# A change to a kernel

A Trainium2 kernel in Tile. Each change is traced through the code before it is run; then its result is given, and at the end why.

## The inputs

The reference program's inputs, by name, type and shape:

~~~text
x: float32 [64, 256, 256]
adj: float32 [256, 256]
L0_gnn_W1: float32 [512, 256]
L0_gnn_b1: float32 [256]
L0_gnn_W2: float32 [256, 1]
L0_gnn_b2: float32 [1]
L0_gnn_Wa: float32 [256, 256]
L0_gnn_ba: float32 [256]
L0_gnn_Wm: float32 [256, 256]
L0_gnn_bm: float32 [256]
L0_gnn_beta1: float32 []
L0_gnn_beta2: float32 []
L0_gnn_beta3: float32 []
L1_gnn_W1: float32 [512, 256]
L1_gnn_b1: float32 [256]
L1_gnn_W2: float32 [256, 1]
L1_gnn_b2: float32 [1]
L1_gnn_Wa: float32 [256, 256]
L1_gnn_ba: float32 [256]
L1_gnn_Wm: float32 [256, 256]
L1_gnn_bm: float32 [256]
L1_gnn_beta1: float32 []
L1_gnn_beta2: float32 []
L1_gnn_beta3: float32 []
L2_gnn_W1: float32 [256, 256]
L2_gnn_W2: float32 [256]
L2_gnn_b2: float32 [1]
L2_gnn_bias2: float32 [256]
L3_gnn_W1: float32 [512, 256]
L3_gnn_b1: float32 [256]
L3_gnn_W2: float32 [256, 1]
L3_gnn_b2: float32 [1]
L3_gnn_Wa: float32 [256, 256]
L3_gnn_ba: float32 [256]
L3_gnn_Wm: float32 [256, 256]
L3_gnn_bm: float32 [256]
L3_gnn_beta1: float32 []
L3_gnn_beta2: float32 []
L3_gnn_beta3: float32 []
~~~

## The kernel

This version passes the check below. Parts that the changes do not touch are left out, as marked.

~~~python
from contextlib import ExitStack
import concourse.bass as bass
import concourse.tile as tile
from concourse import mybir
from concourse.masks import make_identity
from concourse._compat import with_exitstack
FP = mybir.dt.float32
I32 = mybir.dt.int32
AF = mybir.ActivationFunctionType
ALU = mybir.AluOpType
AX = mybir.AxisListType
P = 128
B, N, D = 64, 256, 256
GNN = ("L0_gnn_", "L1_gnn_", "L3_gnn_")
LAST = GNN[2]
LEFT = 64
REST, DIAGONAL, BLOCKS = 0, 1, 5
EARLY = slice(0, BLOCKS + 16)
LATE = slice(BLOCKS + 16, BLOCKS + 32)
REST_OF_IT = (99, 99)
FAST = [(k, 0, i) for k in range(2) for i in range(4)] + [(0, 1, 0), (0, 1, 1)]
FETCHED = [(1, 1, i) for i in range(4)] + [(0, 1, 2), (0, 1, 3)]
COPIES = {0: (4, 2, 1, 0), 1: (6, 2, 1, 0), 3: (8, 2, 0, 1)}
FETCH_U = (-1, 0, 1, 2, 3, 4, 5)
FETCH_AHEAD = 3
VEC = {}
for _l in GNN:
    for _n in ("b1", "W2", "ba", "bm"):
        VEC[_l + _n] = len(VEC)
VEC["L2_gnn_W2"] = len(VEC)
SCA = {}
for _l in GNN:
    for _n in ("b2", "beta1", "beta2", "beta3"):
        SCA[_l + _n] = len(SCA)
SCA["L2_gnn_b2"] = len(SCA)
def blk(c):
    return slice(c * P, (c + 1) * P)
def quarter(q):
    return slice(q * 64, (q + 1) * 64)
class Scratch:
    def __init__(self, t):
        self.t, self.used = t, 0
    def tile(self, shape, dtype, name):
        n = 1
        for x in shape[1:]:
            n *= x
        t = self.t[0 : shape[0], self.used : self.used + n]
        self.used += n
        return t if len(shape) == 2 else t.rearrange("p (x y) -> p x y", y=shape[2])
@with_exitstack
def adj_seq_kernel(ctx: ExitStack, tc: tile.TileContext, a: dict, out: bass.AP):
    nc = tc.nc
    mm = nc.tensor.matmul
    const = ctx.enter_context(tc.tile_pool(name="const", bufs=1))
    ident = const.tile([P, P], FP, name="ident")
    make_identity(nc, ident)
    adj = const.tile([P, 2, N], FP, name="adj")
    nc.sync.dma_start(out=adj, in_=a["adj"].rearrange("(c p) v -> p c v", p=P))
    vecs = const.tile([P, len(VEC), 2], FP, name="vecs")
    nc.scalar.dma_start(out=vecs, in_=a["vecs"])
    scas = const.tile([P, len(SCA)], FP, name="scas")
    nc.scalar.dma_start(out=scas, in_=a["scas"].partition_broadcast(P))
    def row(name, source):
        t = const.tile([P, D], FP, name=name)
        nc.scalar.dma_start(out=t, in_=source.partition_broadcast(P))
        return t
    def vec(name, c):
        return vecs[:, VEC[name], c : c + 1]
    def sca(name):
        return scas[:, SCA[name] : SCA[name] + 1]
    bias2 = row("bias2", a["L2_gnn_bias2"])
    w1, wa, wm, b1row, w2row, zbias = {}, {}, {}, {}, {}, {}
    for l in GNN:
        w1[l] = const.tile([P, 2, 2, D], FP, name=l + "w1")
# ... lines 75 to 80 left out
        for kept, n, beta in ((wm, "Wm", "beta3"), (wa, "Wa", "beta2")):
            kept[l] = const.tile([P, 2, D], FP, name=l + n)
            nc.sync.dma_start(out=kept[l], in_=a[l + n].rearrange("(c p) e -> p c e", p=P))
            nc.gpsimd.tensor_scalar(kept[l], kept[l], sca(l + beta), None, ALU.mult)
        zbias[l] = const.tile([P, 2], FP, name=l + "zbias")
        zb = const.tile([P, 2], FP, name=l + "zb")
# ... lines 87 to 92 left out
    for l in GNN:
        halfb2[l] = const.tile([P, 1], FP, name=l + "halfb2")
        nc.vector.tensor_scalar(halfb2[l], sca(l + "b2"), 0.5, None, ALU.mult)
    twob2 = const.tile([P, 1], FP, name="twob2")
    nc.vector.tensor_scalar(twob2, sca("L2_gnn_b2"), 2.0, None, ALU.mult)
    ones = const.tile([P, P], FP, name="ones")
    nc.gpsimd.memset(ones, 1.0)
    w2q = const.tile([P, 2, D + 1], FP, name="w2q")
    nc.sync.dma_start(out=w2q[:, :, 0:D], in_=a["L2_gnn_W1T"].rearrange("(c p) e -> p c e", p=P))
    qb = const.tile([P, 2, P], FP, name="qb")
    halves = (slice(0, 64), slice(64, P))
    def counts(pool, pc):
        mask = pool.tile([P, 2, N], FP, name="mask")
        nc.vector.tensor_scalar(mask, adj, 0.0, None, ALU.not_equal)
        nc.gpsimd.affine_select(
            out=mask, in_=mask, compare_op=ALU.not_equal, fill=0.0, base=0,
            pattern=[[P, 2], [-1, N]], channel_multiplier=1,
        )
        upto = pool.tile([P, 8, 64], FP, name="upto")
        flat = mask.rearrange("p m v -> p (m v)")
        nc.vector.tensor_tensor_scan(upto.rearrange("p s v -> p (s v)"), flat, flat, 0.0, ALU.add, ALU.bypass)
        past = pool.tile([P, 8], FP, name="past")
        nc.vector.memset(past, 0.0)
        nc.vector.tensor_copy(past[:, 1:8], upto[:, 0:7, 63])
        deg = pool.tile([P, 8], FP, name="deg")
        nc.vector.tensor_tensor(deg, upto[:, :, 63], past, ALU.subtract)
        lower = pool.tile([P, P], FP, name="lower")
        same = pool.tile([P, P], FP, name="same")
        other = pool.tile([P, P], FP, name="other")
        for t in (lower, same, other):
            nc.gpsimd.memset(t, 0.0)
        for h in halves:
            nc.gpsimd.affine_select(
                out=lower[h, h], in_=ones[h, h], compare_op=ALU.is_gt, fill=0.0, base=0,
                pattern=[[1, 64]], channel_multiplier=-1,
            )
            nc.gpsimd.tensor_copy(same[h, h], ones[h, h])
        nc.gpsimd.tensor_copy(other[0:1, 64:P], ones[0:1, 64:P])
        t = pc()
        mm(out=t[:, 0:8], lhsT=lower, rhs=deg, start=True, stop=True)
        mm(out=t[:, 8:16], lhsT=same, rhs=deg, start=True, stop=True)
        first = pool.tile([P, 8], FP, name="first")
        nc.vector.tensor_copy(first, t[:, 0:8])
        last = pool.tile([P, 8], FP, name="last")
        nc.vector.tensor_tensor(last, first, deg, ALU.add)
        over = pool.tile([P, 8], FP, name="over")
        nc.vector.tensor_scalar(over, t[:, 8:16], -128.0, 0.0, ALU.add, ALU.max)
        begin = pool.tile([P, 9], FP, name="begin")
        nc.vector.memset(begin, 0.0)
        nc.vector.tensor_tensor_scan(begin[:, 1:9], over, over, 0.0, ALU.add, ALU.bypass)
        t = pc()
        mm(out=t[:, 0:1], lhsT=other, rhs=begin[:, 8:9], start=True, stop=True)
        nc.vector.tensor_scalar(begin, begin, t[:, 0:1], None, ALU.add)
        number = pool.tile([P, 8, 64], FP, name="number")
        shift = pool.tile([P, 8], FP, name="shift")
        nc.vector.tensor_tensor(shift, first, past, ALU.subtract)
        nc.vector.tensor_tensor(number, upto, shift.unsqueeze(2).to_broadcast([P, 8, 64]), ALU.add)
        nc.vector.tensor_tensor(number, number, mask.rearrange("p m (s v) -> p (m s) v", v=64), ALU.mult)
        return first, last, begin, number
    many = const.tile([1, 1], I32, name="many")
    with tc.tile_pool(name="pc", bufs=2, space=bass.MemoryType.PSUM) as pc, tc.tile_pool(name="cnt", bufs=1) as cnt:
        begin = counts(cnt, lambda: pc.tile([P, 16], FP, tag="pc", name="pc"))[2]
        end = pc.tile([1, 1], FP, name="end")
        mm(out=end, lhsT=ident[:, P - 1 : P], rhs=begin[:, 8:9], start=True, stop=True)
        nc.vector.tensor_scalar(many, end, float(LEFT), None, ALU.is_gt)
        bmrow = cnt.tile([P, D], FP, name="bmrow")
        nc.scalar.dma_start(out=bmrow, in_=a["rows"][VEC[LAST + "bm"]].partition_broadcast(P))
        nc.vector.tensor_scalar(zbrow, zbrow, sca(LAST + "beta2"), None, ALU.mult)
        nc.vector.scalar_tensor_tensor(zbrow, bmrow, sca(LAST + "beta3"), zbrow, ALU.mult, ALU.add)
        w2n = cnt.tile([P, 2, D], FP, name="w2n")
        nc.sync.dma_start(out=w2n, in_=a["L2_gnn_W1"].rearrange("(c p) e -> p c e", p=P))
        t = pc.tile([P, 2], FP, name="qt")
        for m in range(2):
            for c in range(2):
                mm(out=t[:, m : m + 1], lhsT=w2n[:, c, blk(m)], rhs=vec("L2_gnn_W2", c), start=c == 0, stop=c == 1)
        nc.vector.tensor_copy(w2q[:, :, D], t)
        for c in range(2):
            nc.vector.tensor_scalar(qb[:, c, :], ones, w2q[:, c, D : D + 1], None, ALU.mult)
    too_many = nc.values_load(
        many, min_val=0, max_val=1, skip_runtime_bounds_check_because="a comparison's result is 0 or 1"
    )
    def open_pools(stack):
        pool = lambda name, bufs, **k: stack.enter_context(tc.tile_pool(name=name, bufs=bufs, **k))
        k = dict(fm=pool("fm", 2), wk=pool("wk", 2), one=pool("one", 1))
        k["ps"] = pool("ps", 5, space=bass.MemoryType.PSUM)
        k["ga"] = pool("ga", 3, space=bass.MemoryType.PSUM)
        return k
    def stages(pools):
        fm, wk, one, ps, ga = (pools[k] for k in ("fm", "wk", "one", "ps", "ga"))
        def psum():
            return ps.tile([P, 2, 256], FP, tag="ps", name="ps")
        def product(o, lhs, rhs):
            for m in range(2):
                for c in range(2):
                    mm(out=o[:, m, :], lhsT=lhs[:, c, blk(m)], rhs=rhs[:, c, :], start=c == 0, stop=c == 1)
        def flip(o, src):
            for m in range(2):
                for c in range(2):
                    nc.tensor.transpose(o[:, m, blk(c)], src[:, c, blk(m)], ident)
        def hT_tile(st):
            return one.tile([P, 2, 2, N], FP, tag="hT" + st["side"], name="hT")
        def h_tile(st, g):
            return fm.tile([P, 2, D], FP, tag=f"h{g}" + st["side"], name=f"h{g}")
        def load(st):
            st["h"] = []
            st["hT"] = hT_tile(st)
            for g in range(2):
                h = h_tile(st, g)
                b = st["b"] + g
                nc.sync.dma_start(out=h, in_=a["x"][bass.ds(b, 1)].rearrange("b (c p) d -> p (b c) d", p=P))
                nc.sync.dma_start(
                    out=st["hT"][:, :, g, :], in_=a["xT"][bass.ds(b, 1)].rearrange("b (c p) n -> p (b c) n", p=P)
                )
                st["h"].append(h)
        def mixed(st, l):
            mT = one.tile([P, 2, 2, N], FP, tag="mT" + st["side"], name="mT")
            for g in range(2):
                t = psum()
                product(t, st["h"][g], adj)
                nc.vector.tensor_tensor(mT[:, :, g, :], t, st["hT"][:, :, g, :], ALU.mult)
                yield 0
            st["mT"] = mT
        def kept(st, l):
            hb = one.tile([P, 2, 2, N], FP, tag="hb", name="hb")
            for i in range(2):
                if l == LAST:
                    for m in range(2):
                        nc.vector.scalar_tensor_tensor(
                            hb[:, i, m, :], st["h"][i][:, m, :], sca(l + "beta1"), zbrow, ALU.mult, ALU.add
                        )
                else:
                    nc.scalar.activation(
                        hb[:, i], st["hT"][:, i], AF.Identity, bias=zbias[l][:, i : i + 1], scale=sca(l + "beta1")
                    )
            return hb
        def finish(st, l):
            sa, mT = st["sa"], st["mT"]
            few_scores = l == GNN[1]
            hb = kept(st, l)
            aT = one.tile([P, 2, 2, N], FP, tag="aT", name="aT")
            for g in range(2):
                t = psum()
                product(t, st["h"][g], sa[:, :, g, :])
                nc.scalar.copy(aT[:, :, g, :], t)
                yield g if few_scores else 1
            if l == LAST:
                for g in range(2):
                    z = psum()
                    for m in range(2):
                        for j, (w, y) in enumerate(((wm[l], mT), (wa[l], aT))):
                            for c in range(2):
                                mm(out=z[:, m, :], lhsT=y[:, c, g, blk(m)], rhs=w[:, c, :],
                                   start=j == 0 and c == 0, stop=j == 1 and c == 1)
                        yield m * (1 + g)
                    o = h_tile(st, g)
                    nc.vector.tensor_tensor(o, hb[:, g], z, ALU.add)
                    nc.sync.dma_start(
                        out=out[bass.ds(st["b"] + g, 1)].rearrange("b (c p) d -> p (b c) d", p=P), in_=o
                    )
                return
            hT = hT_tile(st)
            for m in range(2):
                z = psum()
                for j, (w, y) in enumerate(((wm[l], mT), (wa[l], aT))):
                    for c in range(2):
                        mm(out=z, lhsT=w[:, c, blk(m)], rhs=y[:, c], start=j == 0 and c == 0, stop=j == 1 and c == 1)
                    if j == 0:
                        yield 0
                nc.vector.tensor_tensor(hT[:, m], hb[:, m], z, ALU.add)
                yield m if few_scores else 1 + m
            st["hT"] = hT
            st["h"] = []
            for g in range(2):
                t = psum()
                flip(t, hT[:, :, g, :])
                h = h_tile(st, g)
                nc.scalar.copy(h, t)
                st["h"].append(h)
                yield 0 if few_scores else (1, 1)
        def attention(st):
            hT = st["hT"]
            f, e, eT = [], [], []
            hb = one.tile([P, 2, 2, N], FP, tag="hb", name="hb")
            logits = one.tile([P, 2, 2, N], FP, tag="mT" + st["side"], name="logits")
            own = one.tile([P, 2, 2], FP, tag="own_f", name="own_f")
            rows = psum()
            for c in range(2):
                mm(out=rows, lhsT=qb[:, c, :], rhs=hT[:, c], start=c == 0, stop=c == 1)
            for g in range(2):
                f.append(one.tile([P, 2, D + 2], FP, tag=f"f{g}", name=f"f{g}"))
                nc.gpsimd.memset(f[g][:, :, D + 1 : D + 2], 1.0)
                e.append(one.tile([P, 2, N], FP, tag=f"e{g}", name=f"e{g}"))
                for m in range(2):
                    t = psum().rearrange("p a b -> p (a b)")
                    for c in range(2):
                        mm(out=t[:, 0 : D + 1], lhsT=hT[:, c, g, blk(m)], rhs=w2q[:, c, :], start=c == 0, stop=c == 1)
                    nc.vector.tensor_scalar(own[:, g, m : m + 1], t[:, D : D + 1], twob2, None, ALU.add)
                    nc.scalar.copy(f[g][:, m, 0 : D + 1], t[:, 0 : D + 1])
                    nc.gpsimd.tensor_tensor(hb[:, g, m, :], st["h"][g][:, m, :], bias2, ALU.add)
                    yield 0
                for m in range(2):
                    nc.scalar.activation(
                        logits[:, g, m, :], rows[:, g, :], AF.Identity, bias=own[:, g, m : m + 1]
                    )
            for g in range(2):
                top = one.tile([P, 2], FP, tag=f"top{g}", name="top")
                nc.vector.scalar_tensor_tensor(e[g], logits[:, g], 0.01, logits[:, g], ALU.mult, ALU.max)
                for m in range(2):
                    nc.vector.tensor_tensor_reduce(
# ... lines 302 to 304 left out
                for m in range(2):
                    nc.scalar.activation(
                        e[g][:, m, :], logits[:, g, m, :], AF.Exp, bias=top[:, m : m + 1], scale=-1.0
                    )
                yield 1 + 2 * g
            st["h"], st["hT"] = [], hT_tile(st)
            def flip_h(g):
                t = psum()
                flip(t, st["h"][g])
                nc.scalar.copy(st["hT"][:, :, g, :], t)
            st["flip"] = flip_h
            for g in range(2):
                t = psum()
                flip(t, e[g])
                eT.append(logits[:, g])
                nc.scalar.copy(eT[g], t)
                yield 1
                h = h_tile(st, g)
                for m in range(2):
                    t = psum().rearrange("p a b -> p (a b)")
                    for c in range(2):
                        mm(out=t[:, 0 : D + 2], lhsT=eT[g][:, c, blk(m)], rhs=f[g][:, c, :], start=c == 0, stop=c == 1)
                    r = one.tile([P, 1], FP, tag="r", name="r")
                    nc.vector.reciprocal(r, t[:, D + 1 : D + 2])
                    nc.vector.scalar_tensor_tensor(h[:, m, :], t[:, 0:D], r, hb[:, g, m, :], ALU.mult, ALU.add)
                    if (g, m) == (1, 0):
                        flip_h(0)
                    yield 0
                st["h"].append(h)
        return dict(psum=psum, product=product, load=load, mixed=mixed, finish=finish, attention=attention)
    def few(stack):
        pools = open_pools(stack)
        wk, one, ga = pools["wk"], pools["one"], pools["ga"]
        s = stages(pools)
        psum, mixed, finish, attention, load = (s[k] for k in ("psum", "mixed", "finish", "attention", "load"))
        pick = one.tile([P, 2, 8, P], FP, name="pick")
        gu = one.tile([P, 2, 8, 64], FP, name="gu")
        gva = one.tile([P, 2, 8, 64], FP, name="gva")
        picko = one.tile([P, 4, P], FP, name="picko")
        guo = one.tile([P, 2, P], FP, name="guo")
        gvo = one.tile([P, N], FP, name="gvo")
        ids_u = one.tile([P, len(FETCHED)], I32, name="ids_u")
        ids_v = one.tile([P, len(FETCHED)], I32, name="ids_v")
        left_u = one.tile([P, 1], I32, name="left_u")
        left_v = one.tile([P, 1], I32, name="left_v")
        tables = stack.enter_context(tc.tile_pool(name="tables", bufs=1, space=bass.MemoryType.DRAM))
        diag = one.tile([P, 2, N], FP, name="diag")
        nc.gpsimd.affine_select(
            out=diag, in_=adj, compare_op=ALU.is_equal, fill=0.0, base=0, pattern=[[P, 2], [-1, N]], channel_multiplier=1
        )
        nc.gpsimd.tensor_scalar(diag, diag, 0.5, None, ALU.mult)
        def edges():
            scratch = Scratch(one.tile([P, len(FAST) * 2 * D], FP, tag="preb", name="scratch"))
            flat = lambda: psum().rearrange("p a b -> p (a b)")
            first, last, begin, number = counts(scratch, flat)
            place = scratch.tile([P, P], FP, name="place")
            nc.gpsimd.iota(place, [[1, P]], base=0, channel_multiplier=0, allow_small_or_imprecise_dtypes=True)
            place1 = scratch.tile([P, P], FP, name="place1")
            nc.gpsimd.iota(place1, [[1, P]], base=1, channel_multiplier=0, allow_small_or_imprecise_dtypes=True)
            every = lambda t: t.unsqueeze(1).to_broadcast([P, 8, P])
            each = lambda t, n=P: t.unsqueeze(2).to_broadcast([P, 8, n])
            since = scratch.tile([P, 8, P], FP, name="since")
            until = scratch.tile([P, 8, P], FP, name="until")
            nc.vector.tensor_tensor(since, every(place), each(first), ALU.is_ge)
            nc.vector.tensor_tensor(until, every(place), each(last), ALU.is_lt)
            for k, h in enumerate(halves):
                nc.vector.tensor_tensor(pick[h, k], since[h], until[h], ALU.mult)
            for m in range(2):
                t = psum().rearrange("p a (b e) -> p (a b) e", e=P)
                ms = slice(4 * m, 4 * m + 4)
                for i in range(4):
                    for k, h in enumerate(halves):
                        mm(out=t[halves[1 - k], i, :], lhsT=number[h, 4 * m + i, :], rhs=pick[h, k, 4 * m + i, :],
                           start=True, stop=True)
                for k in range(2):
# ... lines 380 to 383 left out
            lo = scratch.tile([P, 8], FP, name="lo")
            hi = scratch.tile([P, 8], FP, name="hi")
# ... lines 386 to 399 left out
            over = scratch.tile([P, 8, 64], FP, name="over")
# ... lines 401 to 411 left out
            v0 = scratch.tile([P, 4], FP, name="v0")
            nc.gpsimd.iota(v0, [[64, 4]], base=0, channel_multiplier=0, allow_small_or_imprecise_dtypes=True)
            for k, h in enumerate(halves):
                for m in range(2):
# ... lines 416 to 427 left out
                    if here:
                        i, n = here[0][2], len(here)
                        f = FETCHED.index(here[0])
                        for b, x, ids in ((P * m + 64 * k, gu[:, k, ms, :], ids_u), (None, gv, ids_v)):
# ... lines 432 to 435 left out
                            r = scratch.tile([P, 4], FP, name="r")
# ... lines 437 to 449 left out
            gv = scratch.tile([P, N], FP, name="gv")
            nc.scalar.copy(gv, t[:, 2:4, :].rearrange("p a b -> p (a b)"))
            nc.vector.scalar_tensor_tensor(gvo, gv, 0.5, w[:, 0:N], ALU.mult, ALU.mult)
            nodes, y = (since[:, 2 * i : 2 * i + 2, :].rearrange("p a b -> p (a b)") for i in (1, 2))
            nc.gpsimd.iota(nodes, [[1, N]], base=0, channel_multiplier=0, allow_small_or_imprecise_dtypes=True)
            for x, ids in ((guo.rearrange("p a b -> p (a b)"), left_u), (gv, left_v)):
                nc.vector.tensor_tensor(y, x, nodes, ALU.mult)
                r = scratch.tile([P, 1], FP, name="r")
                nc.vector.tensor_reduce(r, y, AX.X, ALU.add)
                for g, h in enumerate(halves):
                    nc.vector.tensor_scalar(ids[h], r[h], 2.0, float(g), ALU.mult, ALU.add)
        def before(st, l):
            hT = st["hT"]
            pu = one.tile([P, 2, 2, D], FP, tag="pu" + st["side"], name="pu")
            pv = one.tile([P, 2, 2, D], FP, tag="pv" + st["side"], name="pv")
            pre = one.tile([P, len(FAST), 2 * D], FP, tag="pre" + st["side"], name="pre")
            flat = lambda t: t.rearrange("p m g d -> p m (g d)")
            order = [(m, g) for m in range(2) for g in range(2)]
            if l == LAST:
                order = [(m, g) for g in range(2) for m in range(2)]
            st["tables"] = [
                tables.tile([N, 2 * D], FP, tag="table" + t + st["side"], name="table" + t) for t in "uv"
            ]
            st["pu"], st["pv"], st["pre"] = pu, pv, pre
            for m, g in order:
                if l == LAST and (m, g) == (1, 0):
                    st["flip"](1)
                t = psum()
                for c in range(2):
                    mm(out=t, lhsT=hT[:, c, g, blk(m)], rhs=w1[l][:, c], start=c == 0, stop=c == 1)
                nc.scalar.copy(pu[:, m, g, :], t[:, 0, :])
                nc.vector.tensor_tensor(pv[:, m, g, :], t[:, 1, :], b1row[l], ALU.add)
                if m == 0:
                    h = halves[0]
                    nc.scalar.copy(pre[h, 0:4, g * D : g * D + D], t[h, 0:1, :].to_broadcast([64, 4, D]))
                if g == 1 and m == 0:
                    for rows, x in zip(st["tables"], (pu, pv)):
                        nc.sync.dma_start(out=rows[blk(m)], in_=flat(x)[:, m])
                if g == 1:
                    rows_v(st, 2 * m, 2, 0)
                yield 1 - m if l != LAST else 0, 1
            for rows, x in zip(st["tables"], (pu, pv)):
                nc.sync.dma_start(out=rows[blk(1)], in_=flat(x)[:, 1])
            yield REST_OF_IT
            yield from mixed(st, l)
        def scores(st, l):
            pu, pv, pre = st["pu"], st["pv"], st["pre"]
            raw = wk.tile([P, LATE.stop], FP, tag="raw", name="raw")
            val = wk.tile([P, LATE.stop], FP, tag="val", name="val")
            rm = one.tile([P, 2, 8, 2, 64], FP, tag="rm", name="rm")
            ro = one.tile([P, N], FP, tag="ro", name="ro")
            st["val"], st["rm"], st["ro"] = val, rm, ro
            def rated(t, i):
                junk = wk.tile([P, D], FP, tag="junk", name="junk")
                nc.vector.scalar_tensor_tensor(
                    junk, t, 0.0, w2row[l], ALU.max, ALU.mult, accum_out=raw[:, i : i + 1]
                )
            def both(t, *cols):
                for g in range(2):
                    rated(t[:, g, :], cols[g])
            def scaled(o, x, i, n):
                nc.gpsimd.tensor_tensor(o, x, val[:, i : i + n].unsqueeze(2).to_broadcast(list(x.shape)), ALU.mult)
            own = one.tile([P, 2, 2, D], FP, tag="own", name="own")
            nc.gpsimd.tensor_tensor(own, pu, pv, ALU.add)
            left = one.tile([P, D], FP, tag="left", name="left")
            fetched = one.tile([P, len(FETCHED), 2, D], FP, tag="fetched", name="fetched")
            pick_of = lambda f: (
                (left, left_u, left_v) if f < 0 else
                (fetched[:, f].rearrange("p g d -> p (g d)"), ids_u[:, f : f + 1], ids_v[:, f : f + 1])
            )
            table_of = lambda t, f: t.rearrange("n (g d) -> (n g) d", g=2) if f < 0 else t
            fetches = []
            for n in range(len(FETCH_U) + FETCH_AHEAD):
                for f, t, op in ((n, 0, ALU.bypass), (n - FETCH_AHEAD, 1, ALU.add)):
                    if 0 <= f < len(FETCH_U):
                        f = FETCH_U[f]
                        to, *ids = pick_of(f)
                        fetches.append((to, table_of(st["tables"][t], f), ids[t], op))
            def fetch(n):
                for to, rows, ids, op in fetches[:n]:
                    nc.gpsimd.indirect_dma_start(
                        out=to, out_offset=None, in_=rows,
                        in_offset=bass.IndirectOffsetOnAxis(ap=ids, axis=0), compute_op=op,
                    )
                del fetches[:n]
            def tile_scores(t, k, m, i):
                col = BLOCKS + 16 * m + 4 * k + i
                both(t, col, col + 8)
            def rated_all(cols, m):
                nc.scalar.activation(val[:, cols], raw[:, cols], AF.Tanh, bias=halfb2[l], scale=0.5)
                nc.scalar.add(val[:, cols], val[:, cols], 1.0)
                if m == 0:
                    scaled(ro.unsqueeze(1), gvo.unsqueeze(1), REST, 1)
                for g in range(2):
                    for k in range(2):
                        ms = slice(4 * m, 4 * m + 4)
                        scaled(rm[:, k, ms, g, :], gva[:, k, ms, :], BLOCKS + 16 * m + 8 * g + 4 * k, 4)
            def made():
                for n, (k, m, i) in enumerate(FAST):
                    t = ga.tile([P, 2, D], FP, tag="ga", name="ga")
                    mm(out=t, lhsT=pick[:, k, 4 * m + i, :], rhs=pre[:, n], start=True, stop=True)
                    tile_scores(t, k, m, i)
                    fetch(2)
                    if n in COPIES:
                        f, tiles, k, m = COPIES[n]
                        rows_u(st, f, tiles, k, m)
                        rows_v(st, f, tiles, k)
                    if n in (2, 4):
                        both(own[:, n // 4], DIAGONAL + n - 2, DIAGONAL + n - 1)
                    if n == 7:
                        rated(left, REST)
                        rated_all(EARLY, 0)
                    yield
            def got():
                for f, block in enumerate(FETCHED):
                    tile_scores(fetched[:, f], *block)
                    if f == 4:
                        early(st)
                    yield
            return made(), got(), lambda: rated_all(LATE, 1)
        def rows_u(st, f, n, k, m):
            h = halves[k]
            nc.scalar.copy(
                st["pre"][h, f : f + n],
                st["pu"][h, m].rearrange("p g d -> p (g d)").unsqueeze(1).to_broadcast([64, n, 2 * D]),
            )
        def rows_v(st, f, n, k):
            for n in range(f, f + n):
                i = FAST[n][2]
                nc.scalar.copy(
                    st["pre"][halves[1 - k], n], st["pv"][halves[i % 2], i // 2].rearrange("p g d -> p (g d)")
                )
        def early(st):
            val, ro = st["val"], st["ro"]
            sa = one.tile([P, 2, 2, N], FP, tag="sa", name="sa")
            sides = [psum(), psum()]
            for m in range(2):
                for g, h in enumerate(halves):
                    mm(out=sides[g][:, m, :], lhsT=guo[h, m, :], rhs=ro[h, :], start=True, stop=True)
            for m in range(2):
                for g in range(2):
                    c = DIAGONAL + 2 * m + g
                    nc.vector.scalar_tensor_tensor(
                        sa[:, m, g, :], diag[:, m, :], val[:, c : c + 1], sides[g][:, m, :], ALU.mult, ALU.add
                    )
            st["sa"] = sa
        def spread(st, l):
            rm, sa = st["rm"], st["sa"]
            for m in range(2):
                t = psum()
                for i in range(4):
                    for k, h in enumerate(halves):
                        mm(out=t[h, :, quarter(i)], lhsT=gu[:, k, 4 * m + i, :], rhs=rm[:, k, 4 * m + i],
                           start=True, stop=True)
                nc.vector.tensor_tensor(sa[:, m], sa[:, m], t, ALU.add)
            yield 1 if l == GNN[1] else 2
        def after(st, l):
            yield 1
            yield from spread(st, l)
            yield from finish(st, l)
        def stream(side, starts):
            sts = [{"b": b, "side": side} for b in starts]
            load(sts[0])
            short = [before(sts[0], GNN[0])]
            for i, st in enumerate(sts):
                yield short, (st, GNN[0])
                yield [after(st, GNN[0]), before(st, GNN[1])], (st, GNN[1])
                yield [after(st, GNN[1]), attention(st), before(st, GNN[2])], (st, GNN[2])
                short = [after(st, GNN[2])]
                if i + 1 < len(sts):
                    load(sts[i + 1])
                    short.append(before(sts[i + 1], GNN[0]))
            yield short, None
        def steps(short):
            for g in short:
                yield from g
        def beside(heavy, light):
            made, got, end = scores(*heavy)
            n = 0
            for step in light:
                p, f = step if isinstance(step, tuple) else (step, 0)
                while p > 0 or f > 0:
                    if p > 0 or n < 8:
                        n += 1
                        next(made, None)
                    if f > 0 and n > 8:
                        next(got, None)
                    p, f = p - 1, f - 1
            for tiles in (made, got):
                for _ in tiles:
                    pass
            end()
        one_, two = stream("a", range(0, B, 4)), stream("b", range(2, B, 4))
        a_, b_ = next(one_), next(two)
        for _ in steps(a_[0]):
            pass
        edges()
        while a_[1] is not None:
            beside(a_[1], steps(b_[0]))
            a_ = next(one_)
            beside(b_[1], steps(a_[0]))
            b_ = next(two)
        for _ in steps(b_[0]):
            pass
    def many_edges(stack):
        pools = open_pools(stack)
        wk, ga = pools["wk"], pools["ga"]
        hidp = stack.enter_context(tc.tile_pool(name="hid", bufs=8))
# ... lines 658 to 660 left out
        for l in GNN:
            sel[l] = pools["one"].tile([P, 2, 63], FP, name=l + "sel")
            nc.gpsimd.memset(sel[l], 0.0)
            for c in range(2):
                nc.vector.tensor_copy(sel[l][:, c, 31:32], vec(l + "W2", c))
        def all_scores(st, l):
            st["sa"] = pools["one"].tile([P, 2, 2, N], FP, tag="sa", name="sa")
            for g in range(2):
# ... lines 669 to 671 left out
                pu = wk.tile([P, 2, N], FP, tag="pu", name="pu")
# ... lines 673 to 676 left out
                pv = wk.tile([P, 2, N], FP, tag="pv", name="pv")
                nc.vector.tensor_copy(pv, t)
                acc = ga.tile([P, 2, N], FP, tag="ga", name="acc")
                n = 0
                for i in range(32):
                    for k in range(2):
                        for q in range(4):
                            r = 32 * q + i
                            hid = hidp.tile([P, 2, N], FP, tag="hid", name="hid")
# ... lines 686 to 694 left out
                x = wk.tile([P, 2, N], FP, tag="x", name="x")
# ... lines 696 to 716 left out
def kernel(**inputs):
# ... lines 718 to 732 left out
    for k, v in laid.items():
        v = np.ascontiguousarray(v)
        arrays[f"in_{k}_dram"] = v
        aps[k] = nc.dram_tensor(f"in_{k}_dram", v.shape, mybir.dt.from_np(v.dtype), kind="ExternalInput").ap()
    out = nc.dram_tensor("out_0_dram", (B, N, D), FP, kind="ExternalOutput").ap()
# ... lines 738 to 742 left out
~~~

## The check

Each version is built for the chip and then run in the instruction-level simulator with its race detector on. The run must end, and the outputs must be finite and agree with the reference within bounds. A version can fail by a data race, a semaphore race, a deadlock, NaN or inf, wrong values, a read of memory that it has not written, or a refusal by the build. The simulator fills memory that was never written with NaN and refuses most reads of bytes that still belong to an earlier tile. Tile gives a tile its slot at its first write; tiles of one tag take their slots in the order in which the code first writes them, while other ready work may be reordered; a deadlock over slots is found when the kernel is built.

## Change 1, to the kernel above

~~~diff
--- before.py
+++ after.py
@@ -1,4 +1,4 @@
-from contextlib import ExitStack
+from contextlib import ExitStack, nullcontext
 import concourse.bass as bass
 import concourse.tile as tile
 from concourse import mybir
@@ -18,11 +18,11 @@
 EARLY = slice(0, BLOCKS + 16)
 LATE = slice(BLOCKS + 16, BLOCKS + 32)
 REST_OF_IT = (99, 99)
-FAST = [(k, 0, i) for k in range(2) for i in range(4)] + [(0, 1, 0), (0, 1, 1)]
-FETCHED = [(1, 1, i) for i in range(4)] + [(0, 1, 2), (0, 1, 3)]
-COPIES = {0: (4, 2, 1, 0), 1: (6, 2, 1, 0), 3: (8, 2, 0, 1)}
-FETCH_U = (-1, 0, 1, 2, 3, 4, 5)
-FETCH_AHEAD = 3
+FAST = [(0, 0, 2), (0, 0, 3)] + [(0, 1, i) for i in range(4)] + [(1, 0, 2), (1, 0, 3)]
+FETCHED = [(k, 0, i) for k in range(2) for i in (0, 1)] + [(1, 1, i) for i in range(4)]
+FIRST = 4
+FETCHES = [(f, 0) for f in range(4)] + [(f, 1) for f in range(4)]
+FETCHES += [(-1, 0), (4, 0), (5, 0), (6, 0), (-1, 1), (7, 0), (4, 1), (5, 1), (6, 1), (7, 1)]
 VEC = {}
 for _l in GNN:
     for _n in ("b1", "W2", "ba", "bm"):
@@ -38,14 +38,15 @@
 def quarter(q):
     return slice(q * 64, (q + 1) * 64)
 class Scratch:
-    def __init__(self, t):
-        self.t, self.used = t, 0
+    def __init__(self, *free):
+        self.free = [[t, 0, size] for t, size in free]
     def tile(self, shape, dtype, name):
         n = 1
         for x in shape[1:]:
             n *= x
-        t = self.t[0 : shape[0], self.used : self.used + n]
-        self.used += n
+        it = next(x for x in self.free if x[1] + n <= x[2])
+        t = it[0][0 : shape[0], it[1] : it[1] + n]
+        it[1] += n
         return t if len(shape) == 2 else t.rearrange("p (x y) -> p x y", y=shape[2])
 @with_exitstack
 def adj_seq_kernel(ctx: ExitStack, tc: tile.TileContext, a: dict, out: bass.AP):
@@ -179,6 +180,9 @@
         return k
     def stages(pools):
         fm, wk, one, ps, ga = (pools[k] for k in ("fm", "wk", "one", "ps", "ga"))
+        feats = [one.tile([P, 2, D + 2], FP, name=f"f{g}") for g in range(2)]
+        for f in feats:
+            nc.gpsimd.memset(f[:, :, D + 1 : D + 2], 1.0)
         def psum():
             return ps.tile([P, 2, 256], FP, tag="ps", name="ps")
         def product(o, lhs, rhs):
@@ -234,7 +238,7 @@
                 t = psum()
                 product(t, st["h"][g], sa[:, :, g, :])
                 nc.scalar.copy(aT[:, :, g, :], t)
-                yield g if few_scores else 1
+                yield 0 if few_scores else (1, g)
             if l == LAST:
                 for g in range(2):
                     z = psum()
@@ -243,7 +247,7 @@
                             for c in range(2):
                                 mm(out=z[:, m, :], lhsT=y[:, c, g, blk(m)], rhs=w[:, c, :],
                                    start=j == 0 and c == 0, stop=j == 1 and c == 1)
-                        yield m * (1 + g)
+                        yield m * (1 + g), m * g
                     o = h_tile(st, g)
                     nc.vector.tensor_tensor(o, hb[:, g], z, ALU.add)
                     nc.sync.dma_start(
@@ -259,28 +263,29 @@
                     if j == 0:
                         yield 0
                 nc.vector.tensor_tensor(hT[:, m], hb[:, m], z, ALU.add)
-                yield m if few_scores else 1 + m
+                yield m if few_scores else (2 * m, 1)
             st["hT"] = hT
             st["h"] = []
             for g in range(2):
                 t = psum()
                 flip(t, hT[:, :, g, :])
                 h = h_tile(st, g)
-                nc.scalar.copy(h, t)
+                if l == GNN[1]:
+                    nc.vector.tensor_tensor(h, t, bias2.unsqueeze(1).to_broadcast([P, 2, D]), ALU.add)
+                else:
+                    nc.scalar.copy(h, t)
                 st["h"].append(h)
-                yield 0 if few_scores else (1, 1)
+                yield 0 if few_scores else (g, 1 - g)
         def attention(st):
-            hT = st["hT"]
-            f, e, eT = [], [], []
-            hb = one.tile([P, 2, 2, N], FP, tag="hb", name="hb")
+            hT, f = st["hT"], feats
+            e, eT = [], []
+            hb = st["h"]
             logits = one.tile([P, 2, 2, N], FP, tag="mT" + st["side"], name="logits")
             own = one.tile([P, 2, 2], FP, tag="own_f", name="own_f")
             rows = psum()
             for c in range(2):
                 mm(out=rows, lhsT=qb[:, c, :], rhs=hT[:, c], start=c == 0, stop=c == 1)
             for g in range(2):
-                f.append(one.tile([P, 2, D + 2], FP, tag=f"f{g}", name=f"f{g}"))
-                nc.gpsimd.memset(f[g][:, :, D + 1 : D + 2], 1.0)
                 e.append(one.tile([P, 2, N], FP, tag=f"e{g}", name=f"e{g}"))
                 for m in range(2):
                     t = psum().rearrange("p a b -> p (a b)")
@@ -288,7 +293,6 @@
                         mm(out=t[:, 0 : D + 1], lhsT=hT[:, c, g, blk(m)], rhs=w2q[:, c, :], start=c == 0, stop=c == 1)
                     nc.vector.tensor_scalar(own[:, g, m : m + 1], t[:, D : D + 1], twob2, None, ALU.add)
                     nc.scalar.copy(f[g][:, m, 0 : D + 1], t[:, 0 : D + 1])
-                    nc.gpsimd.tensor_tensor(hb[:, g, m, :], st["h"][g][:, m, :], bias2, ALU.add)
                     yield 0
                 for m in range(2):
                     nc.scalar.activation(
@@ -318,7 +322,7 @@
                 flip(t, e[g])
                 eT.append(logits[:, g])
                 nc.scalar.copy(eT[g], t)
-                yield 1
+                yield 1 - g, g
                 h = h_tile(st, g)
                 for m in range(2):
                     t = psum().rearrange("p a b -> p (a b)")
@@ -326,10 +330,10 @@
                         mm(out=t[:, 0 : D + 2], lhsT=eT[g][:, c, blk(m)], rhs=f[g][:, c, :], start=c == 0, stop=c == 1)
                     r = one.tile([P, 1], FP, tag="r", name="r")
                     nc.vector.reciprocal(r, t[:, D + 1 : D + 2])
-                    nc.vector.scalar_tensor_tensor(h[:, m, :], t[:, 0:D], r, hb[:, g, m, :], ALU.mult, ALU.add)
+                    nc.vector.scalar_tensor_tensor(h[:, m, :], t[:, 0:D], r, hb[g][:, m, :], ALU.mult, ALU.add)
                     if (g, m) == (1, 0):
                         flip_h(0)
-                    yield 0
+                    yield 0, g
                 st["h"].append(h)
         return dict(psum=psum, product=product, load=load, mixed=mixed, finish=finish, attention=attention)
     def few(stack):
@@ -354,7 +358,10 @@
         )
         nc.gpsimd.tensor_scalar(diag, diag, 0.5, None, ALU.mult)
         def edges():
-            scratch = Scratch(one.tile([P, len(FAST) * 2 * D], FP, tag="preb", name="scratch"))
+            scratch = Scratch(*(
+                (one.tile([P, n * 2 * D], FP, tag=tag + "b", name="scratch"), n * 2 * D)
+                for tag, n in (("pre", len(FAST)), ("fetched", FIRST))
+            ))
             flat = lambda: psum().rearrange("p a b -> p (a b)")
             first, last, begin, number = counts(scratch, flat)
             place = scratch.tile([P, P], FP, name="place")
@@ -470,7 +477,10 @@
             st["tables"] = [
                 tables.tile([N, 2 * D], FP, tag="table" + t + st["side"], name="table" + t) for t in "uv"
             ]
-            st["pu"], st["pv"], st["pre"] = pu, pv, pre
+            own = one.tile([P, 2, 2, D], FP, tag="own", name="own")
+            st["pu"], st["pv"], st["pre"], st["own"] = pu, pv, pre, own
+            t = one.tile([P, FIRST, 2, D], FP, tag="fetched" + st["side"], name="fetched")
+            st["fetched"] = [t[:, f] for f in range(FIRST)]
             for m, g in order:
                 if l == LAST and (m, g) == (1, 0):
                     st["flip"](1)
@@ -479,21 +489,21 @@
                     mm(out=t, lhsT=hT[:, c, g, blk(m)], rhs=w1[l][:, c], start=c == 0, stop=c == 1)
                 nc.scalar.copy(pu[:, m, g, :], t[:, 0, :])
                 nc.vector.tensor_tensor(pv[:, m, g, :], t[:, 1, :], b1row[l], ALU.add)
-                if m == 0:
-                    h = halves[0]
-                    nc.scalar.copy(pre[h, 0:4, g * D : g * D + D], t[h, 0:1, :].to_broadcast([64, 4, D]))
-                if g == 1 and m == 0:
+                if g == 1:
                     for rows, x in zip(st["tables"], (pu, pv)):
                         nc.sync.dma_start(out=rows[blk(m)], in_=flat(x)[:, m])
+                    if m == 0:
+                        fetch(st, FETCHES[: 2 * FIRST])
+                nc.vector.tensor_tensor(own[:, m, g, :], t[:, 0, :], pv[:, m, g, :], ALU.add)
                 if g == 1:
-                    rows_v(st, 2 * m, 2, 0)
-                yield 1 - m if l != LAST else 0, 1
-            for rows, x in zip(st["tables"], (pu, pv)):
-                nc.sync.dma_start(out=rows[blk(1)], in_=flat(x)[:, 1])
+                    if m == 0:
+                        rows_u(st, 0, 2, 0, 0)
+                    rows_v(st, 2 - 2 * m, 2, 0)
+                yield 0, m
             yield REST_OF_IT
             yield from mixed(st, l)
         def scores(st, l):
-            pu, pv, pre = st["pu"], st["pv"], st["pre"]
+            pre = st["pre"]
             raw = wk.tile([P, LATE.stop], FP, tag="raw", name="raw")
             val = wk.tile([P, LATE.stop], FP, tag="val", name="val")
             rm = one.tile([P, 2, 8, 2, 64], FP, tag="rm", name="rm")
@@ -507,66 +517,68 @@
             def both(t, *cols):
                 for g in range(2):
                     rated(t[:, g, :], cols[g])
-            def scaled(o, x, i, n):
-                nc.gpsimd.tensor_tensor(o, x, val[:, i : i + n].unsqueeze(2).to_broadcast(list(x.shape)), ALU.mult)
-            own = one.tile([P, 2, 2, D], FP, tag="own", name="own")
-            nc.gpsimd.tensor_tensor(own, pu, pv, ALU.add)
-            left = one.tile([P, D], FP, tag="left", name="left")
-            fetched = one.tile([P, len(FETCHED), 2, D], FP, tag="fetched", name="fetched")
-            pick_of = lambda f: (
-                (left, left_u, left_v) if f < 0 else
-                (fetched[:, f].rearrange("p g d -> p (g d)"), ids_u[:, f : f + 1], ids_v[:, f : f + 1])
-            )
-            table_of = lambda t, f: t.rearrange("n (g d) -> (n g) d", g=2) if f < 0 else t
-            fetches = []
-            for n in range(len(FETCH_U) + FETCH_AHEAD):
-                for f, t, op in ((n, 0, ALU.bypass), (n - FETCH_AHEAD, 1, ALU.add)):
-                    if 0 <= f < len(FETCH_U):
-                        f = FETCH_U[f]
-                        to, *ids = pick_of(f)
-                        fetches.append((to, table_of(st["tables"][t], f), ids[t], op))
-            def fetch(n):
-                for to, rows, ids, op in fetches[:n]:
-                    nc.gpsimd.indirect_dma_start(
-                        out=to, out_offset=None, in_=rows,
-                        in_offset=bass.IndirectOffsetOnAxis(ap=ids, axis=0), compute_op=op,
-                    )
-                del fetches[:n]
+            own = st["own"]
+            st["left"] = left = one.tile([P, D], FP, tag="left", name="left")
+            t = one.tile([P, len(FETCHED) - FIRST, 2, D], FP, tag="fetched", name="fetched")
+            st["fetched"] += [t[:, f] for f in range(len(FETCHED) - FIRST)]
+            fetched = st["fetched"]
+            fetch(st, FETCHES[2 * FIRST :])
             def tile_scores(t, k, m, i):
                 col = BLOCKS + 16 * m + 4 * k + i
                 both(t, col, col + 8)
             def rated_all(cols, m):
                 nc.scalar.activation(val[:, cols], raw[:, cols], AF.Tanh, bias=halfb2[l], scale=0.5)
-                nc.scalar.add(val[:, cols], val[:, cols], 1.0)
+                st["rated"] = nc.scalar.add(val[:, cols], val[:, cols], 1.0)
                 if m == 0:
-                    scaled(ro.unsqueeze(1), gvo.unsqueeze(1), REST, 1)
+                    nc.scalar.mul(ro, gvo, val[:, REST : REST + 1])
                 for g in range(2):
                     for k in range(2):
                         ms = slice(4 * m, 4 * m + 4)
-                        scaled(rm[:, k, ms, g, :], gva[:, k, ms, :], BLOCKS + 16 * m + 8 * g + 4 * k, 4)
+                        i = BLOCKS + 16 * m + 8 * g + 4 * k
+                        nc.vector.tensor_tensor(
+                            rm[:, k, ms, g, :], gva[:, k, ms, :],
+                            val[:, i : i + 4].unsqueeze(2).to_broadcast([P, 4, 64]), ALU.mult
+                        )
             def made():
                 for n, (k, m, i) in enumerate(FAST):
                     t = ga.tile([P, 2, D], FP, tag="ga", name="ga")
                     mm(out=t, lhsT=pick[:, k, 4 * m + i, :], rhs=pre[:, n], start=True, stop=True)
                     tile_scores(t, k, m, i)
-                    fetch(2)
-                    if n in COPIES:
-                        f, tiles, k, m = COPIES[n]
-                        rows_u(st, f, tiles, k, m)
-                        rows_v(st, f, tiles, k)
-                    if n in (2, 4):
-                        both(own[:, n // 4], DIAGONAL + n - 2, DIAGONAL + n - 1)
-                    if n == 7:
-                        rated(left, REST)
-                        rated_all(EARLY, 0)
+                    if n < 3:
+                        with tc.issue_after(past[-1]) if past else nullcontext():
+                            rows_u(st, 2 * n + 2, 2, n // 2, 1 - n // 2)
+                            if n:
+                                rows_v(st, 2 * n + 2, 2, n // 2)
+                    if n < 2:
+                        both(own[:, n], DIAGONAL + 2 * n, DIAGONAL + 2 * n + 1)
                     yield
             def got():
                 for f, block in enumerate(FETCHED):
-                    tile_scores(fetched[:, f], *block)
-                    if f == 4:
+                    if f == FIRST:
+                        rated(left, REST)
+                        rated_all(EARLY, 0)
+                    tile_scores(fetched[f], *block)
+                    if f == FIRST + 1:
                         early(st)
                     yield
-            return made(), got(), lambda: rated_all(LATE, 1)
+            def end():
+                rated_all(LATE, 1)
+                past.append(st["rated"].ins)
+            return made(), got(), end
+        def fetch(st, what):
+            for f, x in what:
+                rows = st["tables"][x]
+                if f < 0:
+                    to, ids = st["left"], (left_u, left_v)[x]
+                    rows = rows.rearrange("n (g d) -> (n g) d", g=2)
+                else:
+                    to, ids = st["fetched"][f].rearrange("p g d -> p (g d)"), (ids_u, ids_v)[x][:, f : f + 1]
+                    if f < FIRST:
+                        rows = rows[blk(0)]
+                nc.gpsimd.indirect_dma_start(
+                    out=to, out_offset=None, in_=rows, in_offset=bass.IndirectOffsetOnAxis(ap=ids, axis=0),
+                    compute_op=(ALU.bypass, ALU.add)[x],
+                )
         def rows_u(st, f, n, k, m):
             h = halves[k]
             nc.scalar.copy(
@@ -625,20 +637,19 @@
                 yield from g
         def beside(heavy, light):
             made, got, end = scores(*heavy)
-            n = 0
             for step in light:
                 p, f = step if isinstance(step, tuple) else (step, 0)
                 while p > 0 or f > 0:
-                    if p > 0 or n < 8:
-                        n += 1
+                    if p > 0:
                         next(made, None)
-                    if f > 0 and n > 8:
+                    if f > 0:
                         next(got, None)
                     p, f = p - 1, f - 1
             for tiles in (made, got):
                 for _ in tiles:
                     pass
             end()
+        past = []
         one_, two = stream("a", range(0, B, 4)), stream("b", range(2, B, 4))
         a_, b_ = next(one_), next(two)
         for _ in steps(a_[0]):
~~~

### Trace

1. The hunks, in order.
- Imports gain `nullcontext`. FAST has 8 tiles, FETCHED 8, FIRST is 4, and a flat FETCHES list has 18 entries.
- `Scratch` takes several (tile, size) regions.
- `stages` makes `feats` once and sets their ones column by memset.
- `finish` and `attention` change yields. Layer 1 adds `bias2` while evacuating the flip, and `hb` becomes `st["h"]`.
- `edges` takes scratch from tags `preb` and `fetchedb`.
- `before` makes `own` and tag `fetched`+side, calls `fetch` in its m == 0 trip, and changes its row copies.
- `scores` drops its fetch list, makes `left` and the second `fetched` tile, and moves scaling to ScalarE and VectorE.
- `made` copies rows under `tc.issue_after`. `got` rates `left` and EARLY at f == 4 and calls `early` at f == 5.
- `fetch` becomes a function of `few`. `beside` loses `n`, and `past = []` appears before the streams.

2. Scratch capacity. The regions hold 8·512 = 4096 and 4·512 = 2048 floats.
`counts` takes mask 512, upto 512, past 8, deg 8, three squares 384, first, last and over 24, begin 9, number 512, shift 8: 1977. `place` and `place1` bring 2233, and `since` 3257. `until` would reach 4281, so it goes to the second region and leaves 1024 there.
lo, hi and over take 528 of the 839 left in the first. v0 and gv then need 260. The old single region was 5120, and the printed tiles without the `r` tiles total 4281 + 16 + 512 + 4 + 256 = 5069, so unseen ones had at most 51 floats. The second region's 1024 absorbs what the first cannot, so `next(...)` finds room.

3. Row copies into `pre`. For layer 0 `order` is (0,0), (0,1), (1,0), (1,1).
At (0,1), `rows_u(st, 0, 2, 0, 0)` fills pre[0:64, 0:2] from pu block 0, whose g halves are both written by then. `rows_v(st, 2, 2, 0)` fills partitions 64-127 of tiles 2 and 3 (i = 0, 1) from pv block 0. At (1,1), `rows_v(st, 0, 2, 0)` serves tiles 0 and 1 (i = 2, 3) from pv block 1.
`made` at n = 0 fills the u halves of tiles 2, 3; n = 1 both halves needed by 4, 5; n = 2 both halves of 6, 7. Tile n reads pre[:, n] only after these copies in program order. No unwritten part of `pre` is read.

4. Are the new operands legal?
`own` adds `t[:, 0, :]` in PSUM to `pv` in SBUF, one PSUM input on VectorE. The layer-1 `h` adds a PSUM `t` and an SBUF broadcast. `nc.scalar.mul(ro, gvo, val[...])` takes a [P, 1] scale. None breaks the one-PSUM-input limit that the Trainium skill's PSUM page gives for VectorE, and GpSimd receives no PSUM operand.

5. Attention without its own `hb`. `hb = st["h"]` keeps the list object before `st["h"], st["hT"] = [], hT_tile(st)`, so the old tiles stay named. Tag `h{g}`+side has 2 slots: one for the old h and one for the new. `flip_h` reads the new list. `feats` are written in column D+1 once and in 0:D+1 each time, so the full D+2 read is covered.

6. Does the one-slot `own` tag, shared by sides and now made in `before`, lock up? In the first `beside`, side b's `own` is first written while side a's reads, in `made` at n = 0 and 1, come later in program order: the yields of `before` are (0, m), which advance only `got`, and `made` starts at REST_OF_IT.
Side a's reads need `own` of a, `junk` and `raw`; none depends on side b's `own`. Since ready work may be reordered, the slot can be freed, so the printed lines force no cycle. It stays a lesser risk.

7. `issue_after(past[-1])` holds ScalarE copies behind the previous `end()`'s add. `past` is empty in the first `beside`, so `nullcontext()` is used. Later the earlier add is traced before the copies, so that edge points backward in program order and makes no cycle by itself.

8. Index blocks for the early fetches. FETCHED[0:4] are (0,0,0), (0,0,1), (1,0,0), (1,0,1). Their u rows lie in m = 0, rows 0-127; their v rows are quarters 0 and 1, rows 0-127 too. `rows = rows[blk(0)]` covers both, and blk(0) is stored by the two DMAs just before `fetch`. The code that builds the ids is partly left out, but these ranges agree. Destination writes (bypass, then add to the same tile) are ordered by Tile's tracking.

9. Who writes the ids before that fetch? The new `before` has `fetch(st, FETCHES[: 2 * FIRST])` at m == 0, g == 1. `fetch` takes `(ids_u, ids_v)[x][:, f : f + 1]` as `IndirectOffsetOnAxis`.
Both are bare tiles made in `few` by `one.tile([P, len(FETCHED)], I32, ...)`, with no memset. The printed writer setup is in `edges`, in the tuple `(P * m + 64 * k, gu[:, k, ms, :], ids_u), (None, gv, ids_v)`.

10. Running the end of `few` by hand: `a_, b_ = next(one_), next(two)` loads both sides and hands out `short = [before(sts[0], GNN[0])]`, not yet run. `for _ in steps(a_[0]): pass` then runs side a's `before` fully. In its second trip, (0,1), it issues 8 indirect DMAs: f = 0..3 with ids_u, then f = 0..3 with ids_v. Only after that loop comes `edges()`, which the diff leaves in place.

11. Did an order or another writer close that? Formerly the fetches sat in `scores`, called from `beside`, after `edges()`. Now the first are traced ahead of it. Tile orders by program order of accesses, so a read traced before the first write has no producer to wait on; at best the later write waits for the read. A tile also gets its slot at its first write, so `ids_u` at that read has no written bytes. The offsets are never-written memory, and the fetch rows would be arbitrary. This is on every schedule.

12. Weighing. The unwritten offset read in side a's first `before` is certain and comes at the start of the run. The `own` slot order is only a possibility, and SBUF totals cannot be formed, with the fetch and pre tags growing about 4 KiB net. The forecast is a read of memory that was never written, at the first indirect fetch through `ids_u`; how the builder treats a slotless read is the remaining doubt.

Verdict before the run: it reads memory that it has not written, or goes out of bounds (chance of passing: 4 in 100).

### Result

The version read memory that it had not written, or went out of bounds.

~~~text
RuntimeError: Attempt to read data for sbuf tensor ids_u_6818 (id: 1659) accessed memory that's uninitialized
~~~

## Trying a fix

Steps 9 to 11 hold: `ids_u_6818` is `ids_u`, read by side a's first `fetch` before `edges()`. Calling `edges()` first supplies both id tables. A second read before write: the first `beside` reaches `rated_all(EARLY, 0)` after three `made` tiles; split `REST_OF_IT`.

~~~diff
--- before.py
+++ after.py
@@ -501,5 +501,6 @@
                     rows_v(st, 2 - 2 * m, 2, 0)
                 yield 0, m
-            yield REST_OF_IT
+            yield REST_OF_IT[0], 0
+            yield 0, REST_OF_IT[1]
             yield from mixed(st, l)
         def scores(st, l):
@@ -653,7 +654,7 @@
         one_, two = stream("a", range(0, B, 4)), stream("b", range(2, B, 4))
         a_, b_ = next(one_), next(two)
+        edges()
         for _ in steps(a_[0]):
             pass
-        edges()
         while a_[1] is not None:
             beside(a_[1], steps(b_[0]))
~~~

`ids_u` and `ids_v` gain their writers ahead of every fetch, and the borrowed `preb` and `fetchedb` scratch is still used before side b's own tiles. In the first `beside`, all 8 `made` tiles now precede `got` at f == 4, so `raw` columns 11, 12, 19 and 20 are written. No tile grows. The shared one-slot `own` and the left-out id arithmetic remain risks, though the failing version reached the simulator. Chance of passing: 83 in 100.

The patched version passed the check.

The patched version passed in the simulator and was not run on a chip. That confirms the order of `edges()` and bears out the second repair, though neither hunk was run alone. The patch cures the reported read. It gives up the alternation of `made` and `got` at `REST_OF_IT` in the first `beside`; by the code, running `made` to its end inside `got`, before `rated(left, REST)`, would also mend the second read and keep the alternation up to there. That `edges` fills both id tables rests partly on left-out lines.

## Why change 1 failed

In code without a run-time loop, Tile by itself makes a read wait for a write of what it reads only if that write is traced before it: there, a read of an offset that is traced before any write has no write to wait for. In the first kernel `edges()` also followed the loop over `steps(a_[0])`, and it was safe because `fetch` was called only from `made`, which first runs in `beside`.

The second read falls under the same rule. In the first kernel `rated_all(EARLY, 0)` stood in `made`, after all eight tiles of `m == 0`, and the `n < 8` and `n > 8` tests in `beside` held `got` back. Change 1 moved the call into `got`, left four of those tiles in `made`, and removed the tests. On a chip, by the code, the early fetches would take row numbers from whatever SBUF held.

The trace in hindsight. The forecast was right, and steps 9 to 11 decided it. The trace missed the second unwritten read: step 6 noted that the yields of `before` advance only `got`, but did not follow `got` to f == 4. The run of change 1 stopped at the first read, so no message shows the second; it follows from the code.

The result settles the doubt about "how the builder treats a slotless read": the version was built, and the read was refused at run time. The shared `own` tag of step 6 stays in the patched version, which passed, so that doubt did not become a deadlock. Steps 2, 8 and 9 lean on `edges`, partly left out.

To carry over. When a change moves a read, such as an indirect fetch of its offsets, into an earlier stage, run the driver's first pass in call order and check that the code filling the tiles it reads is called before the first stage that now reads them. Where it moves a read from one generator to another, or drops a gate between them, count their steps in each pass, the first included.
